# A change to a kernel

A Trainium2 kernel in raw Bass. Each change is traced through the code before it is run; then its result is given, and at the end why.

## The inputs

From the reference program:

~~~python
kernel_name = 'mk_cond_resid_d4_seqx_r4_10edf6'
~~~

The reference program's inputs, by name, type and shape:

~~~text
x: float32 [32, 64, 512]
itok_Bx257_0_4111: int32 [32, 257]
itok_B_37_3939: int32 [32]
itok_B_0_7: int32 [32]
itok_B_0_3: int32 [32]
itok_B_0_6: int32 [32]
L0_cond_Wq: float32 [512, 512]
L0_cond_Wk: float32 [256, 512]
L0_cond_Wv: float32 [256, 512]
L0_cond_Wo: float32 [512, 512]
L0_cond_q_norm_scale: float32 [64]
L0_cond_k_norm_scale: float32 [64]
L0_cond_k_blocks: float32 [4112, 4, 16, 64]
L0_cond_v_blocks: float32 [4112, 4, 16, 64]
L1_cond_weights: float32 [8, 64, 64]
L2_cond_W_base: float32 [512, 512]
L2_cond_Wt: float32 [512, 512]
L2_cond_A: float32 [4, 16, 512]
L2_cond_B_w: float32 [4, 512, 16]
L2_cond_Wp: float32 [512, 512]
L2_cond_scaling: float32 [4]
L3_cond_W: float32 [512, 512]
L3_cond_A: float32 [8, 16, 512]
L3_cond_Bm: float32 [8, 512, 16]
L3_cond_scalings: float32 [8]
~~~

## The kernel

This version passes the check below. Parts that the changes do not touch are left out, as marked.

~~~python
import concourse.bass as bass
from concourse import mybir
from contextlib import ExitStack
import numpy as np
NB, NT, D = 32, 64, 512
G, HD = 4, 64
BLOCK, WINDOW, NSLOT = 16, 256, 257
NPOOL = 16 * NSLOT
TILES = NB // 2
C = D // 128
WS = 21
NW = 5
WX = WS + NW
WK = WS * BLOCK
CH = 3
KP = WK // CH
SP_ = KP // BLOCK
NE2, NE3, RANK = 4, 8, 16
STAGES = 3
WINDOWS = 5
NONE = 1 << 20
NEG = 1.0e30
SHIFT = 271
WIN_COLS = 32 * WS
TABLE_ROWS = NB * NSLOT + WS - WS + 4
_WIDTHS = [[("ident", 128), ("same_batch", 128), ("of3", NE3)],
           [("order", NW * NW * NB), ("off", 1), ("toff", NW * BLOCK), ("code", 1), ("ones", NB)],
           [("inv", 32), ("tpos", 1), ("win", 1)]]
CONST, NCONST = {}, [0, 0, 0]
# ... lines 30 to 35 left out
    def put(name, a):
        k, c, w = CONST[name]
        t[k][:a.shape[0], c:c + w] = a.reshape(a.shape[0], w)
# ... lines 39 to 57 left out
def after(eng, sem, value):
    if value > 0:
        eng.wait_ge(sem, value)
def build(nc, xt, xtok, kvrows, wkv, wq, wo, qs, ks, w1, wbn, wt, a2t, b2t, wpt, s2, w3, a3t, b3t, s3,
          table, kvl, subj, ad2, ad3, const, constf, conste, masks, out):
    f32, i32, f16, f32r = mybir.dt.float32, mybir.dt.int32, mybir.dt.float16, mybir.dt.float32r
    ALU, ACT, AX = mybir.AluOpType, mybir.ActivationFunctionType, mybir.AxisListType.X
    ctx = ExitStack()
    with ctx:
        def sb(name, shape, dt=f32):
            return ctx.enter_context(nc.sbuf_tensor(name, shape, dt))
        def sem(name):
            return ctx.enter_context(nc.semaphore(name))
        newkv = nc.dram_tensor("newkv", [NB * NT + 1, 2 * G * HD], f32).ap()
        newkv_t = newkv[1:NB * NT + 1, :].rearrange("(n p) f -> n p f", p=128)
        utab2 = nc.dram_tensor("utab2", [NE3 * NE2, RANK, 512], f32).ap()
        utab3 = nc.dram_tensor("utab3", [NE3, RANK, 512], f32).ap()
        ttab2 = nc.dram_tensor("ttab2", [NE2, 128, C, 2 * RANK], f32).ap()
        ttab3 = nc.dram_tensor("ttab3", [NE3, 128, C, 2 * RANK], f32).ap()
        wtab = nc.dram_tensor("wtab", [8, NT, NT], f32).ap()
        cst = [sb("cst", [128, NCONST[0]]), sb("cst_few", [NB, NCONST[1]]), sb("cst_first", [128, NCONST[2]])]
        def con(name, rows=128):
            k, c, w = CONST[name]
            return cst[k][0:rows, c:c + w]
        ident = con("ident")
        wq_s = [sb(f"wq_{w}", [128, C, 512], f32r) for w in ("hi", "lo")]
        wo_s = [sb(f"wo_{w}", [128, C, 512], f32r) for w in ("hi", "lo")]
        wf_s = [sb(f"wf_{w}", [128, C, 512], f32r) for w in ("hi", "lo")]
# ... lines 86 to 91 left out
        def part(rows, words, dt=f32):
            v = windows[0:rows, at[0]:at[0] + words]
            at[0] += words
            return v if dt == f32 else v.bitcast(dt)
# ... lines 96 to 136 left out
        w1i = [sb(f"w1i{i}", [128, 128]) for i in range(2)]
# ... lines 138 to 154 left out
        def early(name, shape, dt=f32):
            return early_ctx.enter_context(nc.sbuf_tensor(name, shape, dt))
# ... lines 157 to 170 left out
        mask = [sb(f"mask{i}", [128, WK]) for i in range(3)]
        ot_s = [sb(f"ot_{w}", [128, 4, 128], f32r) for w in ("hi", "lo")]
        x1 = wbn_late[:, 0:512]
        xtok_s = stage[0]
        x2_s = [sb(f"x2_{w}", [128, C, 128], f32r) for w in ("hi", "lo")]
        xo = [w3_late[:, 1024 + 512 * i:1536 + 512 * i] for i in range(2)]
        zm = w3_late[:, 0:128]
        tsel = [sb(f"tsel{i}", [128, C, 4, 2 * RANK], f32r) for i in range(2)]
        usel = [stage[1][:], wbn_late[:, 512:1024]]
        banks = ctx.enter_context(nc.psum_tensor("banks", [128, 8, 512], f32))
        bank = [banks[:, i] for i in range(8)]
        sbk = bank[0:4]
        tb = bank[4:6]
        ob = bank[6]
        gb = bank[7]
        names = """l_first l_const l_few l_kvc l_kv l_ad l_scale l_table l_wbn l_w3 l_low l_wt l_wpt l_low3 l_w1tab
            set_dve zeroed row0_stored slot_ready blk_ready blkd_ready blkrow_mm blkrow_ev covered same_ready later_ready
            lose_mm wcode_ready win_mm rows_ready idx_ready tab_ready scale_ready sin_done qtab_ready meta_ready w1_ident
            ka_mm k_sq k_vc k_ss k_ms k_rstd k_t2 k_n k_rot
            wb_ident w3_ident split_hi split_lo up_mm up_ev t2_mm t2_hi t2_ev t3_mm t3_hi t3_ev ct_mm ct_ev u2f_mm u2f_ev
            b3_scaled comb_mm comb_ev wf_mm wf_hi wf_ev u_stored
            l_xtok xq_hi xq_lo q_mm q_sq q_ss q_ms q_rstd q_t2 q_n q_rot qt_mm qt_ev
            kt_mm kt_ev s_mm negs_ready exp_done rinv_ready norm_done pt_mm pt_ev pv_mm ot_hi ot_lo
            wo_mm x1_ready l1_mm x2_hi x2_lo z_mm z_ready out_mm xo_ready""".split()
        S = {n: sem(n) for n in names}
        l_wkv = [sem(f"l_wkv{i}") for i in range(C)]
        l_stage = [sem(f"l_stage{i}") for i in range(STAGES)]
        l_xt = [sem(f"l_xt{i}") for i in range(4)]
        l_mask = [sem(f"l_mask{i}") for i in range(3)]
        l_w1 = [sem(f"l_w1{i}") for i in range(2)]
        l_sel = [sem(f"l_sel{i}") for i in range(2)]
        kv_stored = [sem(f"kv_stored{i}") for i in range(2)]
        stored = [sem(f"stored{i}") for i in range(2)]
        kv_in = [sem(f"kv_in{i}") for i in range(WINDOWS)]
        block = ctx.enter_context(nc.Block())
        splits = [(w[0][:, c], w[1][:, c], src[:, c]) for w, src in ((wq_s, wq), (wo_s, wo)) for c in range(C)]
        PAIRS = TILES // 2
        HW = WX * NB // 2
        HR = WIN_COLS // 2
        def x_count(t):
            return 1 if t == 0 else 4 + t // 4 + (1 if t % 4 else 0)
        def table_half(eng, w, a):
            lo, hi = (nscale[w][:, 32 * h:32 * h + 32].unsqueeze(1).to_broadcast([128, TILES, 32]) for h in (0, 1))
            if a == 0:
                eng.tensor_tensor(costab[w][:, :, 0:32], cosx[:], lo, ALU.mult)
                return eng.tensor_tensor(costab[w][:, :, 32:64], cosx[:], hi, ALU.mult)
            eng.tensor_tensor(sintab[w][:, :, 32:64], sinx[:], lo, ALU.mult)
            return eng.tensor_tensor(sintab[w][:, :, 0:32], nsinx[:], hi, ALU.mult)
        def qb(t):
            return gb if t == 0 else sbk[3]
        def kpair(i):
            return banks[:, 2 * (i % 3):2 * (i % 3) + 2]
        @block.sync
        def _(sp):
            sp.dma_start(wkv_s[:, 0], wkv[:, 0]).then_inc(l_wkv[0], 16)
            sp.dma_start(xt_s[0][:], xt[0]).then_inc(l_xt[0], 16)
            for c in range(1, C):
                sp.dma_start(wkv_s[:, c], wkv[:, c]).then_inc(l_wkv[c], 16)
            for i in range(1, 4):
                sp.dma_start(xt_s[i][:], xt[i]).then_inc(l_xt[i], 16)
            for w, src in (("q", qs), ("k", ks)):
                sp.dma_start(nscale[w][:], src.partition_broadcast(128)).then_inc(S["l_scale"], 16)
            def load_split(k):
                after(sp, S["split_lo"], k - STAGES + 1)
                sp.dma_start(stage[k % STAGES][:], splits[k][2]).then_inc(l_stage[k % STAGES], 16)
            def load_keys_x(i):
                for n in (2 * i + 4, 2 * i + 5):
                    sp.wait_ge(S["ka_mm"], n - 3)
                    if n == 4:
                        sp.wait_ge(S["xq_lo"], 1)
                    sp.dma_start(xt_s[n % 4][:], xt[n]).then_inc(l_xt[n % 4], 16)
            def store_pair(i):
                sp.wait_ge(S["k_rot"], i + 1)
                sp.wait_ge(S["k_vc"], i + 1)
                for a in range(2):
                    sp.dma_start(newkv_t[2 * i + a], kvo[i % 2][:, a]).then_inc(kv_stored[i % 2], 16)
            def load_rows(dst, src, name):
                for c in range(C):
                    sp.dma_start(dst[:, c], src[:, c]).then_inc(S[name], 16)
            def spread_rows():
                sp.wait_ge(S["rows_ready"], 1)
                for s in range(SP_):
                    sp.dma_start(idx_all[BLOCK * s:BLOCK * s + BLOCK].rearrange("p (k c) b -> p k c b", k=2),
                                 rows.rearrange("p k (c s b) -> p k c s b", c=CH, s=SP_)[:, :, :, s, :]).then_inc(S["idx_ready"], 16)
# ... lines 255 to 283 left out
            def load_x(t):
                if t < 4:
                    sp.wait_ge(S["ka_mm"], TILES)
                else:
                    sp.wait_ge(S["xq_lo"], t - 3)
                sp.dma_start(xt_s[t % 4][:], xt[t]).then_inc(l_xt[t % 4], 16)
            def load_mask(b):
                after(sp, S["negs_ready"], 4 * (b - 2))
                o = sp.value_load(offi[0:1, b:b + 1], min_val=0, max_val=SHIFT)
                sp.dma_start(mask[b % 3][:], masks[:, bass.ds(o, WK)]).then_inc(l_mask[b % 3], 16)
            def load_tile(t):
                i = t % 2
                after(sp, S["l1_mm"], t - 1)
                for u in range(2):
                    s = sp.value_load(subj_s[0:1, 2 * t + u:2 * t + u + 1], min_val=0, max_val=7)
                    h = slice(64 * u, 64 * u + 64)
                    sp.dma_start(w1i[i][h, h], wtab[bass.ds(s, 1)].rearrange("a c n -> (a c) n")).then_inc(l_w1[i], 16)
                after(sp, S["out_mm"], t - 1)
                if t == 1:
                    sp.wait_ge(S["wf_mm"], C)
                for u in range(2):
# ... lines 305 to 310 left out
                    for l, tab, a in ((0, utab2, a23), (1, utab3, a3)):
                        sp.dma_start(usel[i][64 * u + 32 * l:64 * u + 32 * l + 32, :],
                                     tab[bass.ds(a, 1)].to_broadcast([2, RANK, 512])).then_inc(l_sel[i], 16)
            def store_out(t):
                sp.wait_ge(S["xo_ready"], t + 1)
                sp.dma_start(out[t], xo[t % 2]).then_inc(stored[t % 2], 16)
            sp.wait_ge(S["meta_ready"], 2)
            load_x(1)
            for i in range(2):
                sp.wait_ge(kv_stored[i], 32 * (PAIRS // 2))
            for b in range(3):
                load_mask(b)
            load_x(2)
            load_x(3)
            load_split(6)
            load_split(7)
            sp.wait_ge(S["w1_ident"], 1)
            sp.dma_start(wtab.rearrange("s c d -> c s d"), w1tab[:]).then_inc(S["u_stored"], 16)
            sp.wait_ge(S["t2_ev"], 1)
            sp.dma_start(ttab2.rearrange("e p c r -> p e (c r)"), t2tab[:].bitcast(f32).rearrange("p e c h r -> p e (c h r)")).then_inc(S["u_stored"], 16)
            sp.wait_ge(S["t3_ev"], 1)
            sp.dma_start(ttab3.rearrange("e p c r -> p e (c r)"), t3tab[:].bitcast(f32).rearrange("p e c h r -> p e (c h r)")).then_inc(S["u_stored"], 16)
            sp.wait_ge(S["b3_scaled"], 1)
            sp.dma_start(utab3, b3_s[:]).then_inc(S["u_stored"], 16)
            for j in range(NE3 // 2):
                sp.wait_ge(S["comb_ev"], j + 1)
                sp.dma_start(utab2[8 * j:8 * j + 8], u2c[j]).then_inc(S["u_stored"], 16)
            sp.wait_ge(S["u_stored"], 16 * 8)
            sp.wait_ge(S["split_lo"], len(splits))
            for k in range(NB):
                t = k // 2
                if k >= 1 and k + 2 < NB:
                    load_mask(k + 2)
                if k % 2 == 0:
                    if t >= 2:
                        store_out(t - 2)
                    load_tile(t)
                    if t + 4 < TILES:
                        load_x(t + 4)
                    after(sp, S["x1_ready"], t)
                    sp.dma_start(xtok_s[:], xtok[t]).then_inc(S["l_xtok"], 16)
            store_out(TILES - 2)
            store_out(TILES - 1)
            for i in range(2):
                sp.wait_ge(stored[i], 8 * TILES)
        @block.gpsimd
        def _(pool):
            P = nc.gpsimd
            P.memset(half[:], -0.5)
            P.memset(qt_s[1][:], 0.0)
            for i in range(2):
                P.memset(w1i[i][:], 0.0)
            P.memset(psum_p[0][:], 0.0).then_inc(S["zeroed"], 1)
            pool.wait_ge(S["zeroed"], 1)
            P.dma_start(newkv[0:1, :], qt_s[1][127:128]).then_inc(S["row0_stored"], 16)
            pool.wait_ge(S["slot_ready"], 1)
            for i in range(2):
                P.indirect_dma_start(blk_i[i][:], None, table, bass.IndirectOffsetOnAxis(ap=slots[:, i:i + 1], axis=0),
                                     bounds_check=NB * NSLOT + 3, oob_is_err=False).then_inc(S["l_table"], 16)
            pool.wait_ge(S["l_table"], 32)
            P.tensor_copy(blk[:, 0:WS], blk_i[0][:])
            P.tensor_copy(blk[:, WS:WX], blk_i[1][:, 0:NW]).then_inc(S["blk_ready"], 1)
            pool.wait_ge(S["blk_ready"], 1)
            pool.wait_ge(S["l_const"], 16)
            P.tensor_tensor(blkd.rearrange("p (s b) -> p s b", b=NB), blk[:].unsqueeze(2).to_broadcast([NB, WX, NB]),
                            con("ident", NB)[:, 0:NB].unsqueeze(1).to_broadcast([NB, WX, NB]), ALU.mult).then_inc(S["blkd_ready"], 1)
            def root(w, value, i):
                pool.wait_ge(S[w + "_ms"], value)
                P.tensor_tensor(rstd[i][:], ms[:], half[:], ALU.pow).then_inc(S[w + "_rstd"], 1)
            def split_low(k):
                pool.wait_ge(S["split_hi"], k + 1)
                P.tensor_tensor(splits[k][1], stage[k % STAGES][:], splits[k][0].bitcast(f32), ALU.subtract).then_inc(S["split_lo"], 1)
            pool.wait_ge(S["scale_ready"], 1)
            pool.wait_ge(S["sin_done"], 1)
            root("k", 1, 0)
            table_half(P, "q", 0)
            root("k", 2, 0)
            table_half(P, "q", 1).then_inc(S["qtab_ready"], 1)
# ... lines 389 to 400 left out
            def gather(b, new):
                i = b % WINDOWS
                if new:
                    pool.wait_ge(kv_in[i], 96 * (b // WINDOWS) + 48)
                for c in range(CH):
                    P.indirect_dma_start(
                        kv_s[i][:, c, :], None, newkv if new else kvrows,
                        bass.IndirectOffsetOnAxis(ap=idx_all[:, new * CH + c, b:b + 1], axis=0),
                        bounds_check=NB * NT if new else NPOOL * BLOCK - 1, oob_is_err=False,
                    ).then_inc(kv_in[i], 16)
            root("k", 7, 0)
# ... lines 412 to 424 left out
            def root_query(t):
                root("q", t + 1, 1)
            for k in range(NB):
# ... lines 428 to 434 left out
                if k + 4 < NB:
                    pool.wait_ge(S["pv_mm"], k)
                    gather(k + 4, 0)
                if k % 2 == 0 and k // 2 + 1 < TILES:
                    root_query(k // 2 + 1)
        @block.scalar
        def _(act):
            A = nc.scalar
# ... lines 443 to 447 left out
            def xq_high(t):
                act.wait_ge(l_xt[t % 4], 16 * x_count(t))
                after(act, S["q_mm"], t)
                A.activation(xq_s[0][:], xt_s[t % 4][:], ACT.Copy).then_inc(S["xq_hi"], 1)
            act.wait_ge(S["tab_ready"], 1)
            A.activation(sinx[:], rest[:], ACT.Sin)
# ... lines 454 to 456 left out
            def key_pair(i):
                act.wait_ge(S["ka_mm"], 2 * i + 2)
                after(act, S["k_ss"], i)
                A.activation(sq[:].rearrange("p (a g) d -> p a g d", a=2),
                             kpair(i)[:, :, 0:256].rearrange("p a (g d) -> p a g d", g=G), ACT.Square).then_inc(S["k_sq"], 1)
                after(act, kv_stored[i % 2], 32 * (i // 2))
                A.activation(kvo[i % 2][:, :, 256:512], kpair(i)[:, :, 256:512], ACT.Copy).then_inc(S["k_vc"], 1)
            def split_high(k):
                act.wait_ge(l_stage[k % STAGES], 16 * (k // STAGES + 1))
                A.activation(splits[k][0], stage[k % STAGES][:], ACT.Copy).then_inc(S["split_hi"], 1)
            def evac(dst, src, ready, done, value=1):
                act.wait_ge(S[ready], value)
                A.activation(dst, src, ACT.Copy).then_inc(S[done], 1)
            key_pair(0)
            for d, s in ((subj_s, subj), (ad2_s, ad2), (ad3_s, ad3)):
# ... lines 472 to 497 left out
            def keys_ev(b):
                for p in range(2):
                    act.wait_ge(S["kt_mm"], 2 * b + p + 1)
                    after(act, S["s_mm"], 4 * (b - 2) + 2 * p + 2)
                    A.activation(kt_s[b % 2][p][:], sbk[p][:, 0:WK], ACT.Copy).then_inc(S["kt_ev"], 1)
            def exps(b, g):
                act.wait_ge(S["negs_ready"], 4 * b + g + 1)
                after(act, S["norm_done"], 4 * (b - 2) + g + 1)
                pr = prob[b % 3][:, g, :]
                A.activation(pr, pr, ACT.Exp, bias=negmax[:, g:g + 1], scale=-1.0,
                             accum_out=psum_p[b % 2][:, g:g + 1]).then_inc(S["exp_done"], 1)
            def probs_ev(b, g):
                act.wait_ge(S["pt_mm"], 4 * b + g + 1)
                after(act, S["pv_mm"], b)
                A.activation(pt_s[g][:], tb[g % 2][0:KP, 0:CH * 128].rearrange("p (c q) -> p c q", c=CH),
                             ACT.Copy).then_inc(S["pt_ev"], 1)
            def attn_high(t):
                act.wait_ge(S["pv_mm"], 2 * t + 2)
                after(act, S["wo_mm"], t)
                A.activation(ot_s[0][:].rearrange("p k (u t) -> p u k t", u=2), ob[:].rearrange("p (u k t) -> p u k t", u=2, k=4),
                             ACT.Copy).then_inc(S["ot_hi"], 1)
            def query_square(t):
                act.wait_ge(S["q_mm"], t + 1)
                after(act, S["q_ss"], t)
                if t == 1:
                    act.wait_ge(S["k_ss"], PAIRS)
                A.activation(sq[:], qb(t)[:].rearrange("p (h d) -> p h d", h=8), ACT.Square).then_inc(S["q_sq"], 1)
            def queries_ev(t):
                act.wait_ge(S["qt_mm"], t + 1)
                after(act, S["s_mm"], 8 * (t - 1))
                A.activation(qt_s[t % 2][:], sbk[2][:], ACT.Copy).then_inc(S["qt_ev"], 1)
            def mixed_high(t):
                act.wait_ge(S["l1_mm"], t + 1)
                after(act, S["out_mm"], t)
                A.activation(x2_s[0][:], gb[:].rearrange("p (c t) -> p c t", c=C), ACT.Copy).then_inc(S["x2_hi"], 1)
            def out_ev(t):
                act.wait_ge(S["out_mm"], t + 1)
                after(act, stored[t % 2], 16 * (t // 2))
                A.activation(xo[t % 2], gb[:], ACT.Copy).then_inc(S["xo_ready"], 1)
            def fold_high(k):
                act.wait_ge(S["wf_mm"], k + 1)
                A.activation(wf_s[0][:, k], (gb if k else ob)[:], ACT.Copy).then_inc(S["wf_hi"], 1)
            queries_ev(0)
            evac(t3tab[:, :, :, 0].rearrange("p e c r -> p c e r"), tb[1][:].rearrange("p (c e r) -> p c e r", c=C, e=NE3), "t3_mm", "t3_hi")
            evac(ct[:], tb[0][:, 0:64], "ct_mm", "ct_ev")
            keys_ev(0)
            act.wait_ge(S["u2f_mm"], 1)
            A.activation(u2f, gb[:], ACT.Copy, scale=s2_s[:]).then_inc(S["u2f_ev"], 1)
            for g in range(G):
                exps(0, g)
# ... lines 548 to 550 left out
            for k in range(NB):
                t, n = k // 2, k + 1
                if k % 2 == 0:
                    if t >= 1:
                        attn_high(t - 1)
                    if t >= 2:
                        out_ev(t - 2)
                    if t + 1 < TILES:
                        query_square(t + 1)
                    keys_ev(n)
                    probs_ev(k, 0)
                    probs_ev(k, 1)
                    if k == 0:
                        fold_high(1)
                    probs_ev(k, 2)
                    probs_ev(k, 3)
                    for g in range(G):
                        exps(n, g)
                else:
                    if t >= 1:
                        mixed_high(t - 1)
                    else:
                        fold_high(2)
                    if t + 1 < TILES:
                        queries_ev(t + 1)
                    if n < NB:
                        keys_ev(n)
                    probs_ev(k, 0)
                    probs_ev(k, 1)
                    if t == 0:
                        fold_high(3)
                    if t + 2 < TILES:
                        xq_high(t + 2)
                    probs_ev(k, 2)
                    probs_ev(k, 3)
                    if n < NB:
                        for g in range(G):
                            exps(n, g)
            attn_high(TILES - 1)
            out_ev(TILES - 2)
            mixed_high(TILES - 1)
            out_ev(TILES - 1)
        @block.vector
        def _(dve):
            V = nc.vector
            n_set = [0]
            def link(ins):
                n_set[0] += 1
                ins.then_inc(S["set_dve"], 1)
                dve.wait_ge(S["set_dve"], n_set[0])
            dve.wait_ge(S["l_kvc"], 16)
            link(V.tensor_scalar(kvc[:, 1:2], kvc[:, 0:1], 4, None, ALU.arith_shift_right))
            V.tensor_copy(kvcf[:, 1:2], kvc[:, 0:1])
            link(V.tensor_copy(kvcf[:, 0:1], kvc[:, 1:2]))
            link(V.tensor_scalar(kvcf[:, 2:3], kvcf[:, 0:1], -16.0, 0.0, ALU.add, ALU.max))
            dve.wait_ge(S["l_first"], 16)
            V.tensor_tensor(kvcf[:, 3:4], kvcf[:, 2:3], con("win", NB), ALU.add)
            link(V.tensor_tensor(kvcf[:, 4:5], kvcf[:, 0:1], con("win", NB), ALU.add))
            V.tensor_copy(slots[:], kvcf[:, 3:5]).then_inc(S["slot_ready"], 1)
            link(V.scalar_tensor_tensor(kvcf[:, 5:6], kvcf[:, 0:1], -16.0, kvcf[:, 1:2], ALU.mult, ALU.add))
            dve.wait_ge(S["l_kv"], 16)
            V.tensor_scalar(kvi[:], kvb[:], 4, None, ALU.arith_shift_right)
            V.tensor_copy(pos[0:64, :], kvb[0:64].rearrange("p (n u) -> p n u", u=2)[:, :, 0])
            V.tensor_copy(kvf[:], kvb[:])
            link(V.tensor_copy(pos[64:128, :], kvb[64:128].rearrange("p (n u) -> p n u", u=2)[:, :, 1]))
            V.tensor_copy(k0f[:], kvi[:])
            link(V.tensor_scalar(pos[:], pos[:], con("tpos"), None, ALU.add))
            inv = con("inv").unsqueeze(1).to_broadcast([128, TILES, 32])
            link(V.tensor_tensor(ang[:], pos[:].unsqueeze(2).to_broadcast([128, TILES, 32]), inv, ALU.mult))
            MAGIC = 1.5 * 2.0 ** 23
            link(V.tensor_scalar(turns[:], ang[:], float(1.0 / (2.0 * np.pi)), MAGIC, ALU.mult, ALU.add))
            link(V.tensor_scalar(turns[:], turns[:], -MAGIC, None, ALU.add))
            c1 = 6.28125
            c2 = float(np.float32(np.round((2 * np.pi - c1) * 2.0 ** 22) / 2.0 ** 22))
            c3 = float(np.float32(2 * np.pi - c1 - c2))
            link(V.scalar_tensor_tensor(rest[:], turns[:], -c1, ang[:], ALU.mult, ALU.add))
            link(V.scalar_tensor_tensor(rest[:], turns[:], -c2, rest[:], ALU.mult, ALU.add))
            link(V.scalar_tensor_tensor(rest[:], turns[:], -c3, rest[:], ALU.mult, ALU.add))
            link(V.tensor_scalar(rest[:], rest[:], 3.1415925, -3.1415925, ALU.min, ALU.max))
            link(V.scalar_tensor_tensor(turns[:], rest[:], -1.0, rest[:], ALU.mult, ALU.max))
            V.tensor_scalar(turns[:], turns[:], -1.0, float(np.pi / 2), ALU.mult, ALU.add).then_inc(S["tab_ready"], 1)
            dve.wait_ge(S["l_few"], 16)
            link(V.tensor_scalar(wt_tok[:], con("toff", NB), kvcf[:, 5:6], None, ALU.subtract))
            link(V.tensor_scalar(wt_ge[:], wt_tok[:], 0.0, None, ALU.is_ge))
            link(V.scalar_tensor_tensor(cover[:], wt_tok[:], float(NT), wt_ge[:], ALU.is_lt, ALU.mult))
            V.scalar_tensor_tensor(code[:], wt_tok[:], con("code", NB), cover[:], ALU.add, ALU.mult).then_inc(S["covered"], 1)
            dve.wait_ge(S["l_scale"], 32)
            V.tensor_scalar(nscale["q"][:], nscale["q"][:], 1.0, None, ALU.add)
            V.tensor_scalar(nscale["k"][:], nscale["k"][:], 1.0, None, ALU.add).then_inc(S["scale_ready"], 1)
            dve.wait_ge(S["scale_ready"], 1)
            dve.wait_ge(S["sin_done"], 1)
# ... lines 642 to 645 left out
            def key_pair(i):
                dve.wait_ge(S["k_sq"], i + 1)
                V.reduce_sum(ss[:], sq[:], AX).then_inc(S["k_ss"], 1)
                dve.wait_ge(S["k_ss"], i + 1)
                V.tensor_scalar(ms[:], ss[:], 1.0 / HD, 1e-6, ALU.mult, ALU.add).then_inc(S["k_ms"], 1)
                dve.wait_ge(S["k_vc"], i + 1)
                after(dve, S["k_rot"], i)
# ... lines 653 to 658 left out
                dve.wait_ge(S["k_t2"], i + 1)
                V.tensor_tensor(t1[:], t1[:], t2[:], ALU.add).then_inc(S["k_n"], 1)
                dve.wait_ge(S["k_rstd"], i + 1)
                dve.wait_ge(S["k_n"], i + 1)
# ... lines 663 to 667 left out
            def index_first():
                dve.wait_ge(S["blkrow_ev"], 2)
                for j in range(NW - 2):
                    last = V.tensor_scalar(same[:, j, :], blkrow, blk[:, WS + j:WS + j + 1], None, ALU.is_equal)
                link(last)
            def index_later():
                dve.wait_ge(S["same_ready"], 1)
                V.tensor_tensor(later, same[:, :, WIN_COLS:], con("order", NB).rearrange("p (j e) -> p j e", j=NW),
                                ALU.mult).then_inc(S["later_ready"], 1)
            def index_code():
                dve.wait_ge(S["lose_mm"], 1)
                V.scalar_tensor_tensor(wcode[:], bank[6][0:NB, 0:NW * BLOCK], 0.0, code[:], ALU.is_equal, ALU.mult).then_inc(S["wcode_ready"], 1)
            def index_rows():
                dve.wait_ge(S["win_mm"], 1)
                for i in range(2):
                    h = slice(HR * i, HR * i + HR)
                    w = bank[6 + i][0:BLOCK, 0:HR]
                    has = (qrot, qt_s[0])[i][0:BLOCK, 0:HR]
                    V.tensor_scalar(none[:, h], w, 0.0, float(NONE), ALU.is_equal, ALU.mult)
                    link(V.tensor_scalar(has, w, 0.0, float(NONE), ALU.is_gt, ALU.mult))
                    V.tensor_tensor(rows[:, 1, h], w, none[:, h], ALU.add)
                    link(V.scalar_tensor_tensor(has, blkrow[0:BLOCK, h], float(BLOCK), has, ALU.mult, ALU.add))
                    last = V.tensor_scalar(rows[:, 0, h], has, con("off", BLOCK), None, ALU.add)
                last.then_inc(S["rows_ready"], 1)
            def meta():
                link(V.tensor_scalar(w0f[:], k0f[:], -16.0, 0.0, ALU.add, ALU.max))
                link(V.scalar_tensor_tensor(w0f[:], w0f[:], 16.0, kvf[:], ALU.mult, ALU.subtract))
                V.tensor_scalar(offi[:], w0f[:], float(SHIFT), None, ALU.add).then_inc(S["meta_ready"], 1)
                dve.wait_ge(S["l_ad"], 16 * 5)
                V.tensor_copy(adf[:, 0, :], ad2_s[:])
                link(V.tensor_copy(adf[:, 1, :], ad3_s[:]))
                link(V.scalar_tensor_tensor(adf[:, 2, :], adf[:, 1, :], float(NE2), adf[:, 0, :], ALU.mult, ALU.add))
                V.tensor_copy(pair_s[:], adf[:, 2, :]).then_inc(S["meta_ready"], 1)
                dve.wait_ge(S["l_w1tab"], 16)
                V.tensor_tensor(w1tab[:], w1tab[:], con("ident", NT)[:, 0:NT].unsqueeze(1).to_broadcast([NT, 8, 64]), ALU.add).then_inc(S["w1_ident"], 1)
            key_pair(0)
            key_pair(1)
# ... lines 705 to 713 left out
            key_pair(6)
            def low(hi, dst, src, ready, value, done):
                dve.wait_ge(S[ready], value)
                V.tensor_tensor(dst, src, hi.bitcast(f32), ALU.subtract).then_inc(S[done], 1)
            def split_low(k):
                dve.wait_ge(S["split_lo"], k)
                low(splits[k][0], splits[k][1], stage[k % STAGES][:], "split_hi", k + 1, "split_lo")
            def query_first(t):
                dve.wait_ge(S["q_sq"], t + 1)
                dve.wait_ge(S["k_rot"], min(7 + t, PAIRS))
                after(dve, S["q_rot"], t)
                src = qb(t)[:].rearrange("p (h d) -> p h d", h=8)
                cos, sin = (x["q"][:, t:t + 1, :] for x in (costab, sintab))
                V.tensor_tensor(t1[:], src, cos.to_broadcast([128, 8, 64]), ALU.mult)
                V.tensor_tensor(t2[:, :, 0:32], src[:, :, 32:64], sin[:, :, 0:32].to_broadcast([128, 8, 32]), ALU.mult)
                V.tensor_tensor(t2[:, :, 32:64], src[:, :, 0:32], sin[:, :, 32:64].to_broadcast([128, 8, 32]), ALU.mult).then_inc(S["q_t2"], 1)
            def query_sums(t):
                V.reduce_sum(ss[:], sq[:], AX).then_inc(S["q_ss"], 1)
                dve.wait_ge(S["q_ss"], t + 1)
                V.tensor_scalar(ms[:], ss[:], 1.0 / HD, 1e-6, ALU.mult, ALU.add).then_inc(S["q_ms"], 1)
                dve.wait_ge(S["q_t2"], t + 1)
                V.tensor_tensor(t1[:], t1[:], t2[:], ALU.add).then_inc(S["q_n"], 1)
            def query_last(t):
                after(dve, S["qt_mm"], t)
                dve.wait_ge(S["q_rstd"], t + 1)
                dve.wait_ge(S["q_n"], t + 1)
                V.tensor_tensor(qrot[:].rearrange("p (h d) -> p h d", h=8), t1[:],
                                rstd[1][:].unsqueeze(2).to_broadcast([128, 8, 64]), ALU.mult).then_inc(S["q_rot"], 1)
# ... lines 742 to 756 left out
            def xq_low(t):
                low(xq_s[0][:], xq_s[1][:], xt_s[t % 4][:], "xq_hi", t + 1, "xq_lo")
# ... lines 759 to 771 left out
            def soft(b, g):
                dve.wait_ge(l_mask[b % 3], 16 * (b // 3 + 1))
                dve.wait_ge(S["s_mm"], 4 * b + g + 1)
                after(dve, S["exp_done"], 4 * (b - 1) + g + 1)
                after(dve, S["pt_mm"], 4 * (b - 3) + g + 1)
                V.tensor_tensor_reduce(out=prob[b % 3][:, g, :], in0=sbk[g][:, 0:WK], in1=mask[b % 3][:],
                                       scale=-1.0 / 16, scalar=3.0e38, op0=ALU.add, op1=ALU.min,
                                       accum_out=negmax[:, g:g + 1]).then_inc(S["negs_ready"], 1)
            def scale(b, p):
                dve.wait_ge(S["exp_done"], 4 * b + 2 * p + 2)
                V.reciprocal(rinv[b % 2][:, 2 * p:2 * p + 2], psum_p[b % 2][:, 2 * p:2 * p + 2]).then_inc(S["rinv_ready"], 1)
                dve.wait_ge(S["rinv_ready"], 2 * b + p + 1)
                for g in (2 * p, 2 * p + 1):
                    pr = prob[b % 3][:, g, :]
                    V.tensor_scalar(pr, pr, rinv[b % 2][:, g:g + 1], None, ALU.mult).then_inc(S["norm_done"], 1)
            def attn_low(t):
                low(ot_s[0][:].rearrange("p k (u t) -> p u k t", u=2), ot_s[1][:].rearrange("p k (u t) -> p u k t", u=2),
                    ob[:].rearrange("p (u k t) -> p u k t", u=2, k=4), "ot_hi", t + 1, "ot_lo")
            def residual(t):
                dve.wait_ge(S["wo_mm"], t + 1)
                dve.wait_ge(S["l_xtok"], 16 * (t + 1))
                V.tensor_tensor(x1, gb[:], xtok_s[:], ALU.add).then_inc(S["x1_ready"], 1)
            def mixed_low(t):
                low(x2_s[0][:], x2_s[1][:], gb[:].rearrange("p (c t) -> p c t", c=C), "x2_hi", t + 1, "x2_lo")
            def ranks(t):
                dve.wait_ge(S["z_mm"], t + 1)
                V.tensor_tensor(zm, tb[0][:, 0:128], con("same_batch"), ALU.mult).then_inc(S["z_ready"], 1)
            def fold_low(k):
                low(wf_s[0][:, k], wf_s[1][:, k], (gb if k else ob)[:], "wf_hi", k + 1, "wf_ev")
            def combine(j):
                dve.wait_ge(S["comb_mm"], j + 1)
                dve.wait_ge(S["u2f_ev"], 1)
                V.scalar_tensor_tensor(u2c[j], tb[j % 2][:], s2_s[:], u2f, ALU.mult, ALU.add).then_inc(S["comb_ev"], 1)
            for g in range(G):
                soft(0, g)
# ... lines 807 to 815 left out
            for k in range(NB):
                t, n = k // 2, k + 1
                if k >= 1:
                    scale(k, 0)
                if k % 2 == 1 and t >= 1:
                    mixed_low(t - 1)
                if k >= 1:
                    scale(k, 1)
                if k % 2 == 0:
                    if t >= 1:
                        attn_low(t - 1)
                    if t + 1 < TILES:
                        query_first(t + 1)
                        query_sums(t + 1)
                    if t >= 1:
                        residual(t - 1)
                    if k == 0:
                        fold_low(1)
                    for g in range(G):
                        soft(n, g)
                    if t + 1 < TILES:
                        query_last(t + 1)
                else:
                    if t == 0:
                        fold_low(2)
                        fold_low(3)
                    if t + 2 < TILES:
                        xq_low(t + 2)
                    if n < NB:
                        for g in range(G):
                            soft(n, g)
                    if t >= 1:
                        ranks(t - 1)
            attn_low(TILES - 1)
            residual(TILES - 1)
            mixed_low(TILES - 1)
            ranks(TILES - 1)
        @block.tensor
        def _(pe):
            mm = nc.tensor.matmul
            def dense(to, lhs, rhs):
                for c in range(C):
                    last = mm(to, lhs(c), rhs(c), start=(c == 0), stop=(c == C - 1))
                return last
            def dense3(to, lhs, rhs, more=False):
                for c in range(C):
                    for a, b in ((0, 0), (0, 1), (1, 0)):
                        last = mm(to, lhs(a, c), rhs(b, c), start=(c == 0 and a == b), stop=(c == C - 1 and a == 1 and not more))
                return last
            def key_tile(n):
                i = n // 2
                pe.wait_ge(l_xt[n % 4], 16 * (n // 4 + 1))
                if n % 2 == 0:
                    after(pe, S["k_vc"], i - 2)
                    after(pe, S["k_t2"], i - 2)
                to = kpair(i)[:, n % 2]
                for c in range(C):
                    if n == 0:
                        pe.wait_ge(l_wkv[c], 16)
                    last = mm(to, xt_s[n % 4][:, c, :], wkv_s[:, c, :], start=(c == 0), stop=(c == C - 1))
                last.then_inc(S["ka_mm"], 1)
            def queries(t):
                pe.wait_ge(S["xq_lo"], t + 1)
                after(pe, S["negs_ready"], 8 * t - 4)
                dense3(qb(t)[:], lambda p, c: xq_s[p][:, c, :], lambda p, c: wq_s[p][:, c, :]).then_inc(S["q_mm"], 1)
            def queries_t(t):
                pe.wait_ge(S["q_rot"], t + 1)
                after(pe, S["negs_ready"], 8 * t - 1)
                o = sbk[2][:].rearrange("p (a v q t) -> p a q v t", a=2, v=2, q=2)
                for k in range(4):
                    last = nc.tensor.transpose(o[:, k // 2, k % 2], qrot[:, 128 * k:128 * k + 128], ident)
                last.then_inc(S["qt_mm"], 1)
            def index_blocks():
                pe.wait_ge(S["blkd_ready"], 1)
                pe.wait_ge(S["l_few"], 16)
                for i in range(2):
                    last = mm(bank[6 + i][0:NB, 0:HW], con("ones", NB), blkd[:, HW * i:HW * i + HW], start=True, stop=True)
                last.then_inc(S["blkrow_mm"], 1)
            def index_lose():
                pe.wait_ge(S["later_ready"], 1)
                pe.wait_ge(S["covered"], 1)
                for j in range(NW):
                    for k in range(NW):
                        last = mm(bank[6][0:NB, BLOCK * j:BLOCK * j + BLOCK], later[:, k, NB * j:NB * j + NB],
                                  cover[:, BLOCK * k:BLOCK * k + BLOCK], start=(k == 0), stop=(k == NW - 1))
                last.then_inc(S["lose_mm"], 1)
            def index_win():
                pe.wait_ge(S["wcode_ready"], 1)
                for i in range(2):
                    for j in range(NW):
                        last = mm(bank[6 + i][0:BLOCK, 0:HR], wcode[:, BLOCK * j:BLOCK * j + BLOCK], same[:, j, HR * i:HR * i + HR],
                                  start=(j == 0), stop=(j == NW - 1))
                last.then_inc(S["win_mm"], 1)
# ... lines 909 to 924 left out
            def turned(to, w, r, n):
                for k in range(C):
                    last = dense(to[:, n * k:n * k + n], lambda c: w[:, c, 128 * k:128 * k + 128], lambda c: r[:, c, :])
                return last
# ... lines 929 to 947 left out
            def combined(j):
                pe.wait_ge(S["ct_ev"], 2)
                pe.wait_ge(S["b3_scaled"], 1)
                pe.wait_ge(S["t3_ev"], 1)
                after(pe, S["comb_ev"], j - 1)
                mm(tb[j % 2][:], ctm[:, 2 * j:2 * j + 2, :], b3_s[:], start=True, stop=True).then_inc(S["comb_mm"], 1)
            def fold(k):
                after(pe, S["wf_ev"], k)
                if k == 1:
                    pe.wait_ge(S["u2f_ev"], 1)
                dense((gb if k else ob)[:], lambda c: wbn_s[:, c, 128 * k:128 * k + 128], lambda c: w3_s[:, c, :]).then_inc(S["wf_mm"], 1)
            def keys_t(b):
                pe.wait_ge(kv_in[b % WINDOWS], 96 * (b // WINDOWS + 1))
                after(pe, S["negs_ready"], 4 * b)
                for p in range(2):
                    for c in range(CH):
                        last = nc.tensor.transpose(sbk[p][:, KP * c:KP * c + KP], kv_s[b % WINDOWS][:, c, 128 * p:128 * p + 128],
                                                   ident[0:KP, 0:KP])
                    last.then_inc(S["kt_mm"], 1)
            def scores(b):
# ... lines 968 to 974 left out
                for g in range(G):
                    p, h = g // 2, g % 2
                    r = slice(64 * h, 64 * h + 64)
                    cols = slice(256 * p + 128 * u, 256 * p + 128 * u + 128)
                    mm(sbk[g][:, 0:WK], qt_s[t % 2][r, cols], kt_s[b % 2][p][r, :], start=True, stop=True).then_inc(S["s_mm"], 1)
            def probs_t(b, g):
                pe.wait_ge(S["norm_done"], 4 * b + g + 1)
                after(pe, S["pt_ev"], 4 * b + g - 1)
                if g == 0 and b % 2 == 0:
                    after(pe, S["z_ready"], b // 2 - 1)
                for c in range(CH):
                    last = nc.tensor.transpose(tb[g % 2][0:KP, 128 * c:128 * c + 128], prob[b % 3][:, g, KP * c:KP * c + KP], ident)
                last.then_inc(S["pt_mm"], 1)
            def values(b):
                t, u = b // 2, b % 2
                after(pe, S["ot_lo"], t)
                for p in range(2):
                    pe.wait_ge(S["pt_ev"], 4 * b + 2 * p + 2)
                    for c in range(CH):
                        for h in range(2):
                            g = 2 * p + h
                            col = 256 * u + 128 * p
                            last = mm(ob[64 * h:64 * h + 64, col:col + 128], kv_s[b % WINDOWS][:, c, 256 + 64 * g:320 + 64 * g],
                                      pt_s[g][:, c, :], start=(c == 0), stop=(c == CH - 1))
                last.then_inc(S["pv_mm"], 1)
            def project(t):
                pe.wait_ge(S["ot_lo"], t + 1)
                if t == 0:
                    pe.wait_ge(S["wf_ev"], C)
                after(pe, S["xo_ready"], t)
                dense3(gb[:], lambda p, c: ot_s[p][:, c, :], lambda p, c: wo_s[p][:, c, :]).then_inc(S["wo_mm"], 1)
            def mix(t):
                pe.wait_ge(S["x1_ready"], t + 1)
                pe.wait_ge(l_w1[t % 2], 32 * (t // 2 + 1))
                for c in range(C):
                    last = mm(gb[:, 128 * c:128 * c + 128], x1[:, 128 * c:128 * c + 128], w1i[t % 2][:], start=True, stop=True)
                last.then_inc(S["l1_mm"], 1)
            def base(t):
                pe.wait_ge(S["x2_lo"], t + 1)
                dense3(gb[:], lambda p, c: x2_s[p][:, c, :], lambda p, c: wf_s[p][:, c, :], more=True)
            def ranks(t, b):
                pe.wait_ge(l_sel[t % 2], 128 * (t // 2 + 1))
                pe.wait_ge(S["x2_lo"], t + 1)
                pe.wait_ge(S["pt_ev"], min(4 * b + 3, 4 * NB))
                for a in range(2):
                    for c in range(C):
                        last = mm(tb[0][:, 0:128], tsel[t % 2][:, c].rearrange("p v r -> p (v r)"), x2_s[a][:, c, :],
                                  start=(a == 0 and c == 0), stop=(a == 1 and c == C - 1))
                last.then_inc(S["z_mm"], 1)
            def up(t):
                pe.wait_ge(S["z_ready"], t + 1)
                mm(gb[:], zm, usel[t % 2][:, :], start=False, stop=True).then_inc(S["out_mm"], 1)
            keys_t(0)
            scores(0)
# ... lines 1029 to 1034 left out
            for k in range(NB):
                t, n = k // 2, k + 1
                if k % 2 == 0:
# ... lines 1038 to 1042 left out
                    if t >= 1:
                        project(t - 1)
                    if k == 0:
                        fold(1)
                    probs_t(k, 2)
                    probs_t(k, 3)
                    scores(n)
                    if k == 0:
                        pe.wait_ge(S["wf_ev"], 1)
                    values(k)
                else:
                    if t >= 1:
                        mix(t - 1)
                    else:
                        fold(2)
                    if t + 1 < TILES:
                        queries_t(t + 1)
                    if n < NB:
                        keys_t(n)
                    probs_t(k, 0)
                    probs_t(k, 1)
                    if t >= 1:
                        base(t - 1)
                    else:
                        fold(3)
                    probs_t(k, 2)
                    probs_t(k, 3)
                    if n < NB:
                        scores(n)
                    if t >= 1:
                        ranks(t - 1, k)
                    values(k)
                    if t >= 1:
                        up(t - 1)
            end = TILES - 1
            project(end)
            mix(end)
            base(end)
            ranks(end, NB)
            up(end)
def kernel(x, itok_Bx257_0_4111, itok_B_37_3939, itok_B_0_7, itok_B_0_3, itok_B_0_6,
           L0_cond_Wq, L0_cond_Wk, L0_cond_Wv, L0_cond_Wo, L0_cond_q_norm_scale, L0_cond_k_norm_scale,
           L0_cond_k_blocks, L0_cond_v_blocks, L1_cond_weights, L2_cond_W_base, L2_cond_Wt, L2_cond_A,
           L2_cond_B_w, L2_cond_Wp, L2_cond_scaling, L3_cond_W, L3_cond_A, L3_cond_Bm, L3_cond_scalings):
    import concourse.bacc as bacc
    from concourse.bass_utils import run_bass_kernel_spmd
    def chunks(a):
        a = np.asarray(a)
        return np.ascontiguousarray(a.reshape(-1, 128, a.shape[1]).transpose(1, 0, 2))
    x = np.asarray(x)
    xf = x.reshape(TILES, 128, D)
    wq = np.asarray(L0_cond_Wq).T.reshape(D, 2, 2, 2, HD)
    wo = np.asarray(L0_cond_Wo).T.reshape(2, 2, 2, HD, D)
    rows = np.concatenate([np.asarray(a).transpose(0, 2, 1, 3).reshape(NPOOL * BLOCK, G * HD)
                           for a in (L0_cond_k_blocks, L0_cond_v_blocks)], axis=1)
    const, constf, conste, masks = constants()
    arrays = dict(
        xt=np.ascontiguousarray(xf.reshape(TILES, 128, C, 128).transpose(0, 3, 2, 1)),
        xtok=np.ascontiguousarray(xf),
        kvrows=rows,
        wkv=chunks(np.concatenate([np.asarray(L0_cond_Wk), np.asarray(L0_cond_Wv)], axis=0).T),
        wq=chunks(wq.transpose(0, 1, 3, 2, 4).reshape(D, 512)),
        wo=chunks(wo.transpose(0, 2, 1, 3, 4).reshape(512, D)),
        qs=np.asarray(L0_cond_q_norm_scale), ks=np.asarray(L0_cond_k_norm_scale),
        w1=np.asarray(L1_cond_weights),
        wbn=chunks(np.asarray(L2_cond_W_base)),
        wt=chunks(L2_cond_Wt),
        a2t=chunks(np.asarray(L2_cond_A).reshape(NE2 * RANK, D).T),
        b2t=chunks(np.asarray(L2_cond_B_w).transpose(1, 0, 2).reshape(D, NE2 * RANK)),
        wpt=chunks(np.asarray(L2_cond_Wp).T),
        s2=np.tile(np.repeat(np.asarray(L2_cond_scaling), RANK), 2)[:, None],
        w3=chunks(np.asarray(L3_cond_W).T),
        a3t=chunks(np.asarray(L3_cond_A).reshape(NE3 * RANK, D).T),
        b3t=np.ascontiguousarray(np.asarray(L3_cond_Bm).transpose(0, 2, 1).reshape(NE3 * RANK, D)),
        s3=np.repeat(np.asarray(L3_cond_scalings), RANK)[:, None],
        table=np.lib.stride_tricks.sliding_window_view(
            np.concatenate([np.asarray(itok_Bx257_0_4111).reshape(-1), np.zeros(WS + 3, np.int32)]), WS),
        kvl=np.asarray(itok_B_37_3939), subj=np.asarray(itok_B_0_7),
        ad2=np.asarray(itok_B_0_3), ad3=np.asarray(itok_B_0_6),
        const=const, constf=constf, conste=conste, masks=masks,
    )
    arrays = {n: np.ascontiguousarray(a) for n, a in arrays.items()}
    nc = bacc.Bacc("TRN2", target_bir_lowering=False, num_devices=1)
    args = {n: nc.dram_tensor(n + "_dram", a.shape, mybir.dt.from_np(a.dtype), kind="ExternalInput").ap()
            for n, a in arrays.items()}
    out = nc.dram_tensor("out_dram", (TILES, 128, D), mybir.dt.float32, kind="ExternalOutput").ap()
    build(nc, out=out, **args)
    r = run_bass_kernel_spmd(nc, [{n + "_dram": a for n, a in arrays.items()}], core_ids=[0])
    return r.results[0]["out_dram"].reshape(NB, NT, D)
~~~

## The check

Each version is built for the chip and then run in the instruction-level simulator with its race detector on. The run must end, and the outputs must be finite and agree with the reference within bounds. A version can fail by a data race, a semaphore race, a deadlock, NaN or inf, wrong values, a read of memory that it has not written, or a refusal by the build. The simulator fills memory that was never written with NaN and refuses most reads of bytes that still belong to an earlier tile. The race detector takes semaphore waits and drains, with what follows from them, as order. Queue order serves between TensorE's matmuls and transposes, except in the row-tile case below; on another engine it does not order a compute instruction's write after an earlier compute instruction's read, whatever the distance. It also counts as data races, when nothing orders them, two engines on one PSUM bank and 32-partition quadrant, reads included; two matmuls from different row tiles of one tiling mode into one bank and quadrant; and two Pool instructions in which different Q7 cores both read or both write the same 16 partitions, the cores being counted from each operand's start partition. A wait on an engine's compute instruction covers its earlier compute instructions. Most reads of SBUF or PSUM bytes last written under another tensor's name are refused, padding included.

## Change 1, to the kernel above

~~~diff
--- before.py
+++ after.py
@@ -218,6 +218,17 @@
             return eng.tensor_tensor(sintab[w][:, :, 0:32], nsinx[:], hi, ALU.mult)
         def qb(t):
             return gb if t == 0 else sbk[3]
+        end = TILES - 1
+        def end_attn(h):
+            return ob[:].rearrange("p (u k t) -> p u k t", u=2, k=4)[:, :, 2 * h:2 * h + 2]
+        def end_project(h):
+            return (sbk[0], sbk[3])[h][:, 0:256]
+        def end_out(h):
+            return (sbk[2], ob)[h][:, 0:256]
+        def end_tokens(o, h):
+            return o[:, 2 * h:2 * h + 2].rearrange("p k (u t) -> p u k t", u=2)
+        def end_mixed(h):
+            return (sbk[1], tb[1])[h][:, 0:256].rearrange("p (c t) -> p c t", c=2)
         def kpair(i):
             return banks[:, 2 * (i % 3):2 * (i % 3) + 2]
         @block.sync
@@ -350,9 +361,11 @@
                     after(sp, S["x1_ready"], t)
                     sp.dma_start(xtok_s[:], xtok[t]).then_inc(S["l_xtok"], 16)
             store_out(TILES - 2)
-            store_out(TILES - 1)
+            for h in range(2):
+                sp.wait_ge(S["xo_ready"], TILES + h)
+                sp.dma_start(out[TILES - 1][:, 256 * h:256 * h + 256], xo[1][:, 256 * h:256 * h + 256]).then_inc(stored[1], 16)
             for i in range(2):
-                sp.wait_ge(stored[i], 8 * TILES)
+                sp.wait_ge(stored[i], 8 * TILES + 16 * i)
         @block.gpsimd
         def _(pool):
             P = nc.gpsimd
@@ -586,10 +599,19 @@
                     if n < NB:
                         for g in range(G):
                             exps(n, g)
-            attn_high(TILES - 1)
-            out_ev(TILES - 2)
-            mixed_high(TILES - 1)
-            out_ev(TILES - 1)
+            act.wait_ge(S["pv_mm"], NB)
+            act.wait_ge(S["wo_mm"], end)
+            A.activation(ot_s[0][:].rearrange("p k (u t) -> p u k t", u=2), ob[:].rearrange("p (u k t) -> p u k t", u=2, k=4),
+                         ACT.Copy).then_inc(S["ot_hi"], 1)
+            out_ev(end - 1)
+            for h in range(2):
+                act.wait_ge(S["l1_mm"], TILES + h)
+                act.wait_ge(S["out_mm"], end)
+                A.activation(x2_s[0][:, 2 * h:2 * h + 2], end_mixed(h), ACT.Copy).then_inc(S["x2_hi"], 1)
+            for h in range(2):
+                act.wait_ge(S["out_mm"], TILES + h)
+                after(act, stored[1], 16 * (end // 2))
+                A.activation(xo[1][:, 256 * h:256 * h + 256], end_out(h), ACT.Copy).then_inc(S["xo_ready"], 1)
         @block.vector
         def _(dve):
             V = nc.vector
@@ -846,10 +868,16 @@
                             soft(n, g)
                     if t >= 1:
                         ranks(t - 1)
-            attn_low(TILES - 1)
-            residual(TILES - 1)
-            mixed_low(TILES - 1)
-            ranks(TILES - 1)
+            for h in range(2):
+                low(end_tokens(ot_s[0], h), end_tokens(ot_s[1], h), end_attn(h), "ot_hi", TILES, "ot_lo")
+            for h in range(2):
+                dve.wait_ge(S["wo_mm"], TILES + h)
+                dve.wait_ge(S["l_xtok"], 16 * TILES)
+                cols = slice(256 * h, 256 * h + 256)
+                V.tensor_tensor(x1[:, cols], end_project(h), xtok_s[:, cols], ALU.add).then_inc(S["x1_ready"], 1)
+            for h in range(2):
+                low(x2_s[0][:, 2 * h:2 * h + 2], x2_s[1][:, 2 * h:2 * h + 2], end_mixed(h), "x2_hi", TILES + h, "x2_lo")
+            ranks(end)
         @block.tensor
         def _(pe):
             mm = nc.tensor.matmul
@@ -1074,12 +1102,41 @@
                     values(k)
                     if t >= 1:
                         up(t - 1)
-            end = TILES - 1
-            project(end)
-            mix(end)
-            base(end)
+            def project_end():
+                pe.wait_ge(S["negs_ready"], 4 * NB)
+                for h in range(2):
+                    cols = slice(256 * h, 256 * h + 256)
+                    for c in range(C):
+                        pe.wait_ge(S["ot_lo"], TILES + c // 2)
+                        for a, b in ((0, 0), (0, 1), (1, 0)):
+                            last = mm(end_project(h), ot_s[a][:, c, :], wo_s[b][:, c, cols], start=(c == 0 and a == b), stop=(c == C - 1 and a == 1))
+                    last.then_inc(S["wo_mm"], 1)
+            def mix_end():
+                pe.wait_ge(l_w1[end % 2], 32 * (end // 2 + 1))
+                pe.wait_ge(S["pt_ev"], 4 * NB)
+                for h in range(2):
+                    pe.wait_ge(S["x1_ready"], TILES + h)
+                    for c in (2 * h, 2 * h + 1):
+                        last = mm(end_mixed(h)[:, c % 2], x1[:, 128 * c:128 * c + 128], w1i[end % 2][:], start=True, stop=True)
+                    last.then_inc(S["l1_mm"], 1)
+            def base_end(h):
+                pe.wait_ge(S["x2_lo"], TILES + h)
+                for v in range(2):
+                    for c in (2 * h, 2 * h + 1):
+                        for a, b in ((0, 0), (0, 1), (1, 0)):
+                            mm(end_out(v), x2_s[a][:, c, :], wf_s[b][:, c, 256 * v:256 * v + 256], start=(c == 0 and a == b), stop=False)
+            def up_end():
+                pe.wait_ge(S["z_ready"], TILES)
+                for h in range(2):
+                    cols = slice(256 * h, 256 * h + 256)
+                    mm(end_out(h), zm, usel[end % 2][:, cols], start=False, stop=True).then_inc(S["out_mm"], 1)
+            project_end()
+            mix_end()
+            base_end(0)
+            pe.wait_ge(S["x2_lo"], TILES + 1)
             ranks(end, NB)
-            up(end)
+            base_end(1)
+            up_end()
 def kernel(x, itok_Bx257_0_4111, itok_B_37_3939, itok_B_0_7, itok_B_0_3, itok_B_0_6,
            L0_cond_Wq, L0_cond_Wk, L0_cond_Wv, L0_cond_Wo, L0_cond_q_norm_scale, L0_cond_k_norm_scale,
            L0_cond_k_blocks, L0_cond_v_blocks, L1_cond_weights, L2_cond_W_base, L2_cond_Wt, L2_cond_A,
~~~

### Trace

**Step 1. Inventory, in diff order.**
- Helpers: `end` = 15 becomes a name of `build`. `end_attn` views `ob`. `end_project` is sbk[0]/sbk[3], banks 0 and 3. `end_out` is sbk[2]/ob, banks 2 and 6. `end_mixed` is sbk[1]/tb[1], banks 1 and 5. All but `end_attn` use columns 0:256.
- SP: tile 15 is stored in two DMAs on `stored[1]`. The final waits become 128 and 144.
- ACT: the token copy stays whole. `x2_hi` and `xo_ready` get two increments each for tile 15.
- DVE: `ot_lo`, `x1_ready` and `x2_lo` get two increments each. `ranks(end)` stays.
- PE: `project_end`, `mix_end`, two `base_end`, `ranks`, `up_end`. `wo_mm`, `l1_mm` and `out_mm` get two increments each. The wait on `xo_ready` in `project` goes away for tile 15.

**Step 2. Semaphore totals.** Tiles 0 to 14 bring `wo_mm`, `l1_mm`, `out_mm`, `ot_lo`, `x1_ready`, `x2_hi`, `x2_lo` and `xo_ready` to 15 each. The two halves give 16 and 17. Every consumer written as `TILES + h` waits for 16, then 17. `ot_hi` and `z_ready` end at 16, as `"ot_hi", TILES` and `wait_ge(S["z_ready"], TILES)` expect. `stored[1]` has seven stores before tile 15 (112), then 128 and 144, so `8 * TILES + 16 * i` = 144 is met. `stored[0]` ends at 128.

**Step 3. Can the tail wait in a circle?** ACT copies tokens after `pv_mm` 32 and `wo_mm` 15. DVE follows on `ot_hi` 16. PE projects on `ot_lo` 16, then 17 for c = 2, 3 (`TILES + c // 2`). ACT's `out_ev(14)` needs `out_mm` 15, issued by `up(14)` in trip k = 31. Next come x1 on DVE, mix on PE, x2 high on ACT, x2 low on DVE, then `base_end(0)`, `ranks` and `base_end(1)`. `up_end` needs `z_ready` 16, which needs `z_mm` 16, issued before it. The chain only goes forward.

**Step 4. Banks 0 and 3 under `project_end`.** Could DVE still be reading scores there? `pe.wait_ge(S["negs_ready"], 4 * NB)` is 128, which is `soft(31, 3)`, the last reader; it covers banks 0 to 3. ACT's key copies and the query readers lie ahead of those scores. The start of `scores` is left out, so its own waits are not judged. In the tail, DVE reads bank 0 after `wo_mm` 16 while PE fills bank 3: different banks. The score matmuls use 64-row tiles, but the wait on DVE also separates them from the full-row matmuls.

**Step 5. Operand halves of the projection.** `end_attn(h)` is [128, u=2, k=2, t=64] and `end_tokens(o, h)` gives the same shape from k-chunks 2h and 2h+1. PE reads chunks 0, 1 after 16 and 2, 3 after 17. `ot_s[0]` is complete already at `ot_hi`, through which DVE came. The overwrite of `ot_s` after `project(14)` rests on `act.wait_ge(S["wo_mm"], end)`, 15.

**Step 6. x1 and mix.** Does the write of x1 meet reads by `mix(14)`? DVE waits for `wo_mm` 16, a later PE instruction, which covers the earlier ones. Half 0 is columns 0:256, exactly chunks c = 0, 1; half 1 serves c = 2, 3. For `xtok_s`, tile 15 is awaited with `16 * TILES`. Output bank 1 was cleared in step 4. Bank 5 held the transposes of `probs_t(31, 1)` and `(31, 3)`; `pe.wait_ge(S["pt_ev"], 4 * NB)` is the last ACT copy. The index `c % 2` places 0, 1 and 2, 3 correctly. Each matmul has `start=True` and is a single-shot group; the PSUM page of the Trainium skill says `first_mm` clears bits and not data, so the neighbour's 128 columns survive.

**Step 7. x2.** ACT writes `x2_s[0]` after `out_mm` 15, which lies behind `base(14)` and `ranks(14)` on PE. DVE's low half waits for `x2_hi` 16 or 17. While DVE reads bank 1, ACT may read bank 5; each bank has one reader at a time, and PE has finished with it by `l1_mm`.

**Step 8. Are the accumulation groups kept intact?** In `base_end(0)`, banks 2 and 6 each get one start, at c = 0 with (0, 0). `base_end(1)` has c = 2, 3, so never a start. Between them `ranks` starts a group in tb[0], bank 4, which by the same page clears only that bank. `up_end` adds with `start=False` into columns 0:256 of each bank. Six products per half and v, twelve in all per output half, match `dense3`. The weight columns `256 * v` pair with `end_out(v)`, and `usel` columns `256 * h` with `end_out(h)`.

**Step 9. Bank 6 is still `ob`.** Could `base_end(0)` overwrite attention output being read? PE waited for `ot_lo` 17, after both DVE reads, and DVE waited for the ACT read. Bank 2 is covered by `negs_ready` 128. Bank 4: the last probability copy is `pt_ev` 127, covered by the wait for 128 in `ranks`, and DVE's `ranks(14)` read precedes the tail DVE work that PE has waited for.

**Step 10. Does `ranks` see all of x2?** Its own wait is only `t + 1` = 16, yet it reads all four chunks. The added `pe.wait_ge(S["x2_lo"], TILES + 1)` directly ahead supplies 17, and also serves `base_end(1)`.

**Step 11. zm and bank 7.** DVE writes `zm` after `z_mm` 16, behind `up(14)`. Dropping the `xo_ready` wait would matter only if PE wrote `gb` again; no tail matmul does, so `out_ev(14)` may read it late.

**Step 12. Output halves.** ACT reads bank 2 after `out_mm` 16 while PE may write bank 6; the second read waits for 17. `xo[1]` is free at `stored[1]` 112. At h = 1 that wait repeats while the first half's store may be incrementing. Can its increments stand in for an older store's? That store is issued only after `xo_ready` 16, which ACT raised after already seeing 112, so the seven older stores are complete on every schedule. The first store reads columns 0:256 while ACT writes 256:512, and the DRAM halves are disjoint. Final waits are for full totals.

**Step 13. Legality and names.** PSUM outputs are fp32, 256 columns in one bank; DVE takes one PSUM input per instruction. GpSimd gets no new work. `end` is no longer assigned in the PE body, so the outer name serves.

**Step 14. Forecast.** No fault was found. The riskiest new access is the base matmul into `ob`, closed by `pe.wait_ge(S["ot_lo"], TILES + c // 2)`; next is `ranks` over all x2, closed by the added wait for 17. Some doubt stays on the repeated `stored[1]` wait. The version should pass.

Verdict before the run: it passes the check (chance of passing: 88 in 100).

### Result

The version passed the check. It also gave the right result on a Trainium2 chip.

## Why change 1 passed

A near version failed with a data race:

~~~text
PsumBankConflict: PSUM bank conflict (core 0): DVE READ(banks) and the earlier Activation READ(banks) both use PSUM bank 6, partitions 0-31, and nothing orders them: the earlier instruction is Activation instruction #463 and engine DVE is only synchronized with Activation instructions through #462.
Prior Instruction I-4709 : ACT Activation out=[dt.float32r@ot_hi_set+256:[[512, 128], [64, 2], [128, 2], [1, 64]]] in=[dt.float32@banks_set+3200:[[4096, 128], [256, 2], [1, 128]], 0, 1, 0] func=ActivationFunctionType.Copy  update:S[ot_hi]++1
[cut]
~~~

From that version to this one (the hunks that bear on the fault; 3 others are left out):

~~~diff
--- before.py
+++ after.py
@@ -598,6 +602,6 @@
             act.wait_ge(S["pv_mm"], NB)
             act.wait_ge(S["wo_mm"], end)
-            for h in range(2):
-                A.activation(end_tokens(ot_s[0], h), end_attn(h), ACT.Copy).then_inc(S["ot_hi"], 1)
+            A.activation(ot_s[0][:].rearrange("p k (u t) -> p u k t", u=2), ob[:].rearrange("p (u k t) -> p u k t", u=2, k=4),
+                         ACT.Copy).then_inc(S["ot_hi"], 1)
             out_ev(end - 1)
             for h in range(2):
@@ -866,10 +870,10 @@
                         ranks(t - 1)
             for h in range(2):
-                low(end_tokens(ot_s[0], h), end_tokens(ot_s[1], h), end_attn(h), "ot_hi", TILES + h, "ot_lo")
+                low(end_tokens(ot_s[0], h), end_tokens(ot_s[1], h), end_attn(h), "ot_hi", TILES, "ot_lo")
             for h in range(2):
                 dve.wait_ge(S["wo_mm"], TILES + h)
                 dve.wait_ge(S["l_xtok"], 16 * TILES)
                 cols = slice(256 * h, 256 * h + 256)
-                V.tensor_tensor(x1[:, cols], sbk[0][:, cols], xtok_s[:, cols], ALU.add).then_inc(S["x1_ready"], 1)
+                V.tensor_tensor(x1[:, cols], end_project(h), xtok_s[:, cols], ALU.add).then_inc(S["x1_ready"], 1)
             for h in range(2):
                 low(x2_s[0][:, 2 * h:2 * h + 2], x2_s[1][:, 2 * h:2 * h + 2], end_mixed(h), "x2_hi", TILES + h, "x2_lo")
~~~

The tail splits tile 15 into halves so that engines overlap, and the easiest break is bank 6, which both ACT and DVE read for the attention output. Here ACT reads all of `ob` in one `A.activation(...)` that raises `ot_hi` to 16, and both DVE halves wait for `"ot_hi", TILES`. That instruction is ACT's only read of bank 6 at this point, so no DVE read can overlap it.

The near version copied by halves and DVE waited for `TILES + h`. After 16, DVE could read its half 0 while ACT read half 1. The message fits: the earlier ACT instruction #463 writes `ot_hi_set+256` and reads `banks_set+3200`, which is 6 × 512 + 128, chunks 2 and 3, so h = 1. DVE was synchronized through #462, likely the h = 0 copy. The DVE instruction is not printed; it is likely the h = 0 `low`.

The rule is the check's, and the PSUM page of the Trainium skill agrees: two engines on one bank and quadrant collide, reads included, even at disjoint columns. The page measured this on trn2. The near version's effect on a chip is not run.

The trace in hindsight. The forecast was right. Steps 5 and 9 together decided it: `ot_s[0]` is complete "already at `ot_hi`", and "DVE waited for the ACT read". Step 14 ranked the base matmul into `ob` as riskiest; the near run puts the sharper edge several stages earlier, at the ACT and DVE reads of bank 6, which step 9 closed in half a sentence. The recounts hold: `negs_ready` 4 × 32 = 128, `stored[1]` 7 × 16 = 112, then 128 and 144, and 12 products per output half. The pass settles, for the checker, the repeated `stored[1]` wait doubted in step 14. Step 4 left the start of `scores` unjudged.

To carry over. When a PSUM evacuation read by two engines is split into halves to overlap them, check each bank and quadrant, not the columns: each read by one engine must be ordered with each read by the other of the same bank and quadrant, even if both only read.
